# A change to a kernel

A Trainium2 kernel in raw Bass. Each change is traced through the code before it is run; then its result is given, and at the end why.

## The inputs

The reference program's inputs, by name, type and shape:

~~~text
L0_attn_hidden_states: float32 [2, 2048, 128]
L0_attn_rel_pos: float32 [1]
L0_attn_Wq: float32 [128, 128]
L0_attn_Wk: float32 [128, 128]
L0_attn_Wv: float32 [128, 128]
L0_attn_Wo: float32 [128, 128]
L0_ffn_Wg: float32 [128, 8]
L0_ffn_W1: float32 [8, 128, 256]
L0_ffn_W2: float32 [8, 256, 128]
~~~

## The kernel

This version passes the check below. Parts that the changes do not touch are left out, as marked.

~~~python
from contextlib import ExitStack
import concourse.bass as bass
from concourse import mybir
F32 = mybir.dt.float32
F32R = mybir.dt.float32r
U32 = mybir.dt.uint32
ALU = mybir.AluOpType
ACT = mybir.ActivationFunctionType
AX_X = mybir.AxisListType.X
P = 128
HEADS = 8
DH = P // HEADS
CHUNK = 64
PAIRS = HEADS // 2
PW = 2 * DH
TILE = 512
GROUPS = TILE // P
CHUNKS = TILE // CHUNK
EXPERTS = 8
HIDDEN = 256
HALVES = HIDDEN // P
LN_EPS = 1e-5
TOP_EPS = 1e-8
BIG = 3.4028234e38
PARTS = 4
DMA = 16
C_IDENT = 0
C_DECAY = C_IDENT + P
C_DQ = C_DECAY + HEADS * CHUNK
C_DK = C_DQ + CHUNK
C_EVEN = C_DK + P
C_ODD = C_EVEN + 1
C_DS = C_ODD + 1
C_SMASK = C_DS + 1
C_LOW = C_SMASK + PW
C_HIGH = C_LOW + 8
C_IOTA = C_HIGH + 8
C_MHALF = C_IOTA + EXPERTS
C_HALF = C_MHALF + GROUPS
C_ALL = C_HALF + GROUPS * 2
class Tile:
    def __init__(self, pair, k, first):
        self.pair, self.k, self.first = pair, k, first
        self.index = pair * 2 + k
        self.parity = k % 2
        self.exists = first >= 0
    def back(self, n):
        return Tile(self.pair, self.k - n, self.first - n)
    def count(self, per_tile, n=None):
        return self.pair * (2 * per_tile) + (self.k * per_tile + (per_tile if n is None else n))
    def count2(self, per_tile):
        return self.pair * per_tile + (self.k // 2 + 1) * per_tile
def tile(n):
    return Tile(n // 2, n % 2, n)
NONE = Tile(0, -9, -9)
def build(nc, x, wq, wk, wv, wo, wg, w1, w2, constants, scratch, out):
# ... lines 57 to 62 left out
    with ExitStack() as ctx:
        def sb(name, shape, dt=F32):
            return ctx.enter_context(nc.sbuf_tensor(name, shape, dt))
        def sem(name):
            return ctx.enter_context(nc.semaphore(name))
        cst = sb("cst", [P, C_ALL])
        w_attn = sb("w_attn", [P, 4, P])
# ... lines 70 to 79 left out
        rstd = sb("rstd", [P, 2, GROUPS])
        xn1 = sb("xn1", [P, GROUPS, P])
        xn1_t = sb("xn1_t", [P, TILE])
        q_m = sb("q_m", [P, 2, TILE])
        q_d = sb("q_d", [P, TILE])
        k_t = sb("k_t", [P, TILE])
        k_d = sb("k_d", [P, GROUPS, P])
        v_z = sb("v_z", [P, GROUPS * PAIRS, 4, DH])
        attn = sb("attn", [P, PAIRS, GROUPS, 2, CHUNK])
        state = sb("state", [P, CHUNKS + 1, PW])
        state_m = sb("state_m", [P, CHUNKS, PW])
        o_t = sb("o_t", [P, GROUPS, 2, CHUNK])
        x2 = sb("x2", [P, 2, GROUPS, P])
        xn2 = sb("xn2", [P, GROUPS, P])
        x_hi = sb("x_hi", [P, 2, TILE], F32R)
        x_lo = sb("x_lo", [P, 2, TILE], F32R)
        top = sb("top", [P, GROUPS])
        logits = sb("logits", [P, GROUPS, EXPERTS])
# ... lines 98 to 110 left out
        scale = sb("scale", [P, 2, EXPERTS, TILE])
# ... lines 112 to 114 left out
        act_f = sb("act_f", [P, 2, HALVES, TILE])
        act_hi = sb("act_hi", [P, 4, HALVES, TILE], F32R)
        act_lo = sb("act_lo", [P, 4, HALVES, TILE], F32R)
        y_t = sb("y_t", [P, GROUPS, P])
        out_sb = sb("out_sb", [P, GROUPS, P])
        h_ps = ctx.enter_context(nc.psum_tensor("h_ps", [P, 2, HALVES, TILE], F32))
        y_ps = ctx.enter_context(nc.psum_tensor("y_ps", [P, TILE], F32))
        bank = [ctx.enter_context(nc.psum_tensor(f"bank{i}", [P, TILE], F32)) for i in range(3)]
        score_bank = (bank[0], bank[1], bank[2], bank[0])
        chunk_bank = (bank[1], bank[2])
        first_loaded = sem("first_loaded")
        w1_loaded, w2_loaded, wg_loaded = sem("w1_loaded"), sem("w2_loaded"), sem("wg_loaded")
        hi_split, lo_split = sem("hi_split"), sem("lo_split")
        zeroed = sem("zeroed")
        x_loaded = [sem(f"x_loaded{i}") for i in range(2)]
        norm_step = [sem(f"norm_step{i}") for i in range(2)]
        variance_ready = [sem(f"variance_ready{i}") for i in range(2)]
        rstd_ready = [sem(f"rstd_ready{i}") for i in range(2)]
        xn1_ready = sem("xn1_ready")
        t1_done = sem("t1_done")
        xn1_t_ready = sem("xn1_t_ready")
        q_done, k_done, v_done, kt_done = sem("q_done"), sem("k_done"), sem("v_done"), sem("kt_done")
        q_m_ready = sem("q_m_ready")
        q_d_ready = sem("q_d_ready")
        k_t_ready = sem("k_t_ready")
        k_d_ready = sem("k_d_ready")
        v_z_ready = sem("v_z_ready")
        qk_done = sem("qk_done")
        attn_ready = sem("attn_ready")
        u_done = sem("u_done")
        state_step = sem("state_step")
        state_ready = sem("state_ready")
        av_done = sem("av_done")
        o_t_ready = sem("o_t_ready")
        wo_done = sem("wo_done")
        x2_ready = sem("x2_ready")
# ... lines 151 to 160 left out
        combine_ready = sem("combine_ready")
        root_ready = sem("root_ready")
        root_t_done = sem("root_t_done")
        root_t_ready = sem("root_t_ready")
# ... lines 165 to 179 left out
        ROUTER_STEPS = 9
        ident = cst[:, C_IDENT:C_IDENT + P]
        def wait_apart(eng, semaphore, value):
            eng.wait_ge(semaphore, value)
            eng.sem_inc(passed[eng.engine], 1)
        def chunk_of(ap, c):
            return ap[..., CHUNK * c:CHUNK * (c + 1)]
        def ring(t, e, n):
            return (EXPERTS * t.parity + e) % n
        def steps(eng, run):
            run(NONE, tile(0))
            run(tile(0), tile(1))
            if LOOP:
                with eng.Fori(0, (tiles - 2) // 2) as pair:
                    run(Tile(pair, 1, 1), Tile(pair, 2, 2))
                    run(Tile(pair, 2, 2), Tile(pair, 3, 3))
            else:
                for n in range(1, tiles - 1):
                    run(tile(n), tile(n + 1))
            run(tile(tiles - 1), NONE)
            run(tile(tiles), NONE)
        block = ctx.enter_context(nc.Block())
        @block.sync
        def _(sp):
            sp.dma_start(x_in[:, 0], x_t[0]).then_inc(x_loaded[0], DMA)
            sp.dma_start(cst[:], constants).then_inc(first_loaded, DMA)
            for n, w in enumerate((wq, wk, wv, wo)):
                sp.dma_start(w_attn[:, n], w).then_inc(first_loaded, DMA)
            sp.dma_start(x_in[:, 1], x_t[1]).then_inc(x_loaded[1], DMA)
            sp.sem_inc(out_free, DMA)
            def scales(t):
                wait_apart(sp, root_t_ready, t.count(1))
                if t.back(2).exists:
                    for j in range(PARTS):
                        sp.wait_ge(scale_loaded[t.parity][j], t.back(2).count2(DMA))
                sp.dma_start(scratch[t.parity].rearrange("(r p) -> r p", p=P), combine_t[:]).then_inc(root_stored, DMA)
                wait_apart(sp, root_stored, t.count(DMA))
                if t.back(2).exists:
                    sp.wait_ge(act_s_ready, t.back(2).count(EXPERTS))
                for j in range(PARTS):
                    part = slice(j * row // PARTS, (j + 1) * row // PARTS)
                    sp.dma_start(scale[:, t.parity].rearrange("p e n -> p (e n)")[:, part],
                                 scratch[t.parity, part].partition_broadcast(P)).then_inc(scale_loaded[t.parity][j], DMA)
            def load(t):
                wait_apart(sp, x2_ready, t.back(2).count(1))
                sp.dma_start(x_in[:, t.parity], x_t[bass.ds(t.index, 1)].rearrange("a p g d -> p (a g) d")
                             ).then_inc(x_loaded[t.parity], DMA)
            def store(t):
                wait_apart(sp, out_ready, t.count(1))
                sp.dma_start(out_t[bass.ds(t.index, 1)].rearrange("a p g d -> p (a g) d"), out_sb[:]
                             ).then_inc(out_free, DMA)
            def both(t):
                scales(t)
                load(Tile(t.pair, t.k + 2, t.first + 2))
                if t.back(1).exists:
                    store(t.back(1))
            both(tile(0))
            both(tile(1))
            if LOOP:
                with sp.Fori(1, tiles // 2 - 1) as pair:
                    both(Tile(pair, 0, 2))
                    both(Tile(pair, 1, 3))
            else:
                for n in range(2, tiles - 2):
                    both(tile(n))
            for n in range(tiles - 2, tiles):
                scales(tile(n))
                store(tile(n - 1))
            store(tile(tiles - 1))
            sp.wait_ge(out_free, DMA * (tiles + 1))
        @block.tensor
        def _(pe):
            def keep_warm(n):
                for _ in range(n):
                    pe.matmul(h_ps[:, 0, 0, 0:256], zeros[:, 0:P], zeros[:], start=True, stop=True)
# ... lines 255 to 294 left out
            def project_qk(a):
                pe.wait_ge(xn1_t_ready, a.count(1))
                if a.back(1).exists:
                    pe.wait_ge(x_lo_ready, a.back(1).count(1))
                pe.matmul(bank[1][:], w_attn[:, 0], xn1_t[:], start=True, stop=True).then_inc(q_done, 1)
                if a.back(1).exists:
                    pe.wait_ge(logits_ready, a.back(1).count(1))
                pe.matmul(bank[2][:], w_attn[:, 1], xn1_t[:], start=True, stop=True).then_inc(k_done, 1)
            def project_v(a):
                for g in range(GROUPS):
                    last = pe.matmul(bank[0][:, P * g:P * (g + 1)], xn1_t[:, P * g:P * (g + 1)], w_attn[:, 2],
                                     start=True, stop=True)
                last.then_inc(v_done, 1)
            def transpose_k(a):
                pe.wait_ge(q_d_ready, a.count(1))
                pe.wait_ge(k_t_ready, a.count(1))
                for g in range(GROUPS):
                    last = pe.transpose(bank[1][:, P * g:P * (g + 1)], k_t[:, P * g:P * (g + 1)], ident)
                last.then_inc(kt_done, 1)
            def scores(a, pair, f):
                if pair == 0:
                    pe.wait_ge(v_z_ready, a.count(1))
                if pair == 1:
                    pe.wait_ge(k_d_ready, a.count(1))
                if pair == 2 and f.exists:
                    pe.wait_ge(root_t_ready, f.count(1))
                if pair == 3:
                    pe.wait_ge(attn_ready, a.count(PAIRS, 1))
                b = score_bank[pair]
                rows = slice(PW * pair, PW * (pair + 1))
                for g in range(GROUPS):
                    for c in range(2):
                        last = pe.matmul(b[CHUNK * c:CHUNK * (c + 1), P * g:P * (g + 1)],
                                         chunk_of(k_t[rows], 2 * g + c), chunk_of(q_m[rows], 2 * g + c),
                                         start=(g == 0), stop=(g == GROUPS - 1), skip_group_check=True)
                last.then_inc(qk_done, 1)
            def state_updates(a):
                wait_apart(pe, attn_ready, a.count(PAIRS, 3))
                for g in range(GROUPS):
                    for pair in range(PAIRS):
                        for c in range(2):
                            rows = slice(CHUNK * c, CHUNK * (c + 1))
                            cols = slice(PW * pair, PW * (pair + 1))
                            last = pe.matmul(chunk_bank[c][cols, PW * g:PW * (g + 1)], k_d[rows, g, cols],
                                             v_z[rows, PAIRS * g + pair, ::3], start=(g == 0),
                                             stop=(g == GROUPS - 1), skip_group_check=True)
                last.then_inc(u_done, 1)
            def outputs(a, groups):
                if 0 in groups:
                    pe.wait_ge(attn_ready, a.count(PAIRS))
                    wait_apart(pe, state_ready, a.count(1))
                for g in groups:
                    for j in range(2):
                        for pair in range(PAIRS):
                            for c in range(2):
                                rows = slice(CHUNK * c, CHUNK * (c + 1))
                                pe.matmul(chunk_bank[c][PW * pair:PW * (pair + 1), CHUNK * g:CHUNK * (g + 1)],
                                          v_z[rows, PAIRS * g + pair, 2 * j:2 * j + 2], attn[rows, pair, g, j],
                                          start=(g == 0 and j == 0), stop=False, skip_group_check=True)
                for g in groups:
                    for c in range(2):
                        for pair in range(PAIRS):
                            rows = slice(PW * pair, PW * (pair + 1))
                            last = pe.matmul(chunk_bank[c][rows, CHUNK * g:CHUNK * (g + 1)], state_m[rows, 2 * g + c],
                                             chunk_of(q_d[rows], 2 * g + c), start=False,
                                             stop=(g == GROUPS - 1), skip_group_check=True)
                if GROUPS - 1 in groups:
                    last.then_inc(av_done, 1)
            def project_out(a, p):
                if p.exists:
                    pe.wait_ge(out_ready, p.count(1))
                pe.wait_ge(o_t_ready, a.count(1))
                for g in range(GROUPS):
                    last = pe.matmul(bank[0][:, P * g:P * (g + 1)], o_t[:, g], w_attn[:, 3], start=True, stop=True)
                last.then_inc(wo_done, 1)
            def transpose_xn2(a):
                pe.wait_ge(xn2_ready, a.count(1))
                for g in range(GROUPS):
                    last = pe.transpose(bank[1][:, P * g:P * (g + 1)], xn2[:, g], ident)
                last.then_inc(t2_done, 1)
            def route(a):
                if a.first == 0:
                    pe.wait_ge(hi_split, 2)
                    pe.wait_ge(lo_split, 2)
                pe.wait_ge(x_hi_ready, a.count(1))
                pe.wait_ge(x_lo_ready, a.count(1))
                for g in range(GROUPS):
                    o = bank[2][:, EXPERTS * g:EXPERTS * (g + 1)]
                    hi, lo = (part[:, a.parity, P * g:P * (g + 1)] for part in (x_hi, x_lo))
                    pe.matmul(o, lo, wg_hi[:], start=True, stop=False)
                    pe.matmul(o, hi, wg_lo[:], start=False, stop=False)
                    last = pe.matmul(o, hi, wg_hi[:], start=False, stop=True)
                last.then_inc(router_done, 1)
            def transpose_roots(f):
                pe.wait_ge(combine_ready, f.count(1))
                pe.transpose(bank[2][0:EXPERTS * GROUPS, 0:P], combine_r[:].rearrange("p e g -> p (e g)"), ident
                             ).then_inc(root_t_done, 1)
            def transpose_y(p, a):
                if not p.exists:
                    return
                if a.exists:
                    pe.wait_ge(attn_ready, a.count(PAIRS))
                elif p.first == tiles - 2:
                    pe.wait_ge(x2_ready, tiles)
                else:
                    pe.wait_ge(out_ready, p.back(1).count(1))
                pe.wait_ge(y_t_ready, p.count(1))
                for g in range(GROUPS):
                    last = pe.transpose(bank[0][:, P * g:P * (g + 1)], y_t[:, g], ident)
                last.then_inc(yt_done, 1)
            def run(f, a):
                p = f.back(1)
                on = f.exists and f.first < tiles
                def expert(do, n):
                    if n >= 0 and on:
                        do(f, n)
                    if n < 0 and p.exists:
                        do(p, EXPERTS + n)
                def w2_slot(n):
                    if n % EXPERTS:
                        expert(w2_low, n - 1)
                    expert(w2_high, n)
                def warm(n):
                    if not f.exists:
                        keep_warm(n)
# ... lines 420 to 429 left out
                    project_v(a)
                w2_slot(-3)
                if a.exists:
                    transpose_k(a)
                expert(w1_product, 0)
                if on:
                    transpose_roots(f)
                if a.exists:
                    scores(a, 0, f)
                    scores(a, 1, f)
# ... lines 440 to 450 left out
                transpose_y(p, a)
                w2_slot(0)
                if a.exists:
                    outputs(a, (0, 1))
                expert(w1_product, 3)
                if a.exists:
                    outputs(a, (2, 3))
                warm(WARM[2])
                w2_slot(1)
                if a.exists:
# ... lines 461 to 468 left out
                warm(WARM[4])
            pe.wait_ge(zeroed, 1)
            keep_warm(WARM[5])
            pe.wait_ge(first_loaded, 5 * DMA)
            steps(pe, run)
        @block.vector
        def _(dve):
# ... lines 476 to 492 left out
            def statistics_x(a):
                dve.wait_ge(x_loaded[a.parity], a.count2(DMA))
                norm_statistics(a, 0, x_in[:, a.parity])
            def normalise_x(a):
                if a.back(1).exists:
                    dve.wait_ge(t1_done, a.back(1).count(1))
                normalise(a, 0, x_in[:, a.parity], xn1, xn1_ready)
            def scale_h(t, e):
                if e % (EXPERTS // PARTS) == 0:
                    dve.wait_ge(scale_loaded[t.parity][e // (EXPERTS // PARTS)], t.count2(DMA))
                dve.wait_ge(h_done, t.count(EXPERTS, e + 1))
                if EXPERTS * t.first + e >= 2:
                    dve.wait_ge(act_f_ready, t.count(EXPERTS, e - 1))
                nc.vector.scalar_tensor_tensor(
                    out=act_s[:, ring(t, e, 2)], in0=h_ps[:, ring(t, e, 2)], scalar=0.0,
                    in1=scale[:, t.parity, e].unsqueeze(1).to_broadcast([P, HALVES, TILE]),
                    op0=ALU.max, op1=ALU.mult).then_inc(act_s_ready, 1)
            def decay_q(a):
                dve.wait_ge(q_m_ready, a.count(1))
                if a.back(1).exists:
                    dve.wait_ge(av_done, a.back(1).count(1))
                nc.vector.tensor_tensor(
                    q_d[:].rearrange("p (c i) -> p c i", i=CHUNK), bank[1][:].rearrange("p (c i) -> p c i", i=CHUNK),
                    cst[:, C_DQ:C_DQ + CHUNK].unsqueeze(1).to_broadcast([P, CHUNKS, CHUNK]), ALU.mult
                ).then_inc(q_d_ready, 1)
            def low(t, e):
                dve.wait_ge(act_f_ready, t.count(EXPERTS, e + 1))
                if EXPERTS * t.first + e >= 4:
                    dve.wait_ge(y_done, t.count(EXPERTS, e - 3))
                nc.vector.tensor_tensor(act_lo[:, ring(t, e, 4), 1], act_f[:, ring(t, e, 2), 1],
                                        act_hi[:, ring(t, e, 4), 1].bitcast(F32), ALU.subtract
                                        ).then_inc(act_lo2_ready, 1)
            def copy_v(a):
                dve.wait_ge(v_done, a.count(1))
                nc.vector.tensor_copy(v_z[:, :, ::3], bank[0][:].rearrange("p (n h d) -> p n h d", h=2, d=DH)
                                      ).then_inc(v_z_ready, 1)
            def decay_k(a):
                dve.wait_ge(kt_done, a.count(1))
                nc.vector.tensor_tensor(
                    k_d[:], bank[1][:].rearrange("p (g d) -> p g d", d=P),
                    cst[:, C_DK:C_DK + P].unsqueeze(1).to_broadcast([P, GROUPS, P]), ALU.mult
                ).then_inc(k_d_ready, 1)
            def decay_scores(a, pair):
                dve.wait_ge(qk_done, a.count(PAIRS, pair + 1))
                table = cst[:, C_DECAY + P * pair:C_DECAY + P * (pair + 1)]
                nc.vector.tensor_tensor(
                    attn[:, pair].rearrange("p g j i -> p g (j i)"),
                    score_bank[pair][:].rearrange("p (g n) -> p g n", n=P),
                    table.unsqueeze(1).to_broadcast([P, GROUPS, P]), ALU.mult).then_inc(attn_ready, 1)
            def scan_states(a):
                if a.back(1).exists:
                    dve.wait_ge(state_step, a.back(1).count(CHUNKS + 1))
                else:
                    dve.wait_ge(zeroed, 3)
                nc.vector.tensor_scalar(state[:, 0], state[:, CHUNKS], cst[:, bass.ds(a.index + C_LOW, 1)],
                                        cst[:, bass.ds(a.index + C_HIGH, 1)], ALU.max, ALU.min
                                        ).then_inc(state_step, 1)
                dve.wait_ge(u_done, a.count(1))
                for c in range(CHUNKS):
                    dve.wait_ge(state_step, a.count(CHUNKS + 1, c + 1))
                    nc.vector.scalar_tensor_tensor(
                        out=state[:, c + 1], in0=state[:, c], scalar=cst[:, C_DS:C_DS + 1],
                        in1=chunk_bank[c % 2][:, PW * (c // 2):PW * (c // 2 + 1)], op0=ALU.mult, op1=ALU.add
                    ).then_inc(state_step, 1)
                dve.wait_ge(state_step, a.count(CHUNKS + 1))
                nc.vector.tensor_tensor(
                    state_m[:], state[:, 0:CHUNKS],
                    cst[:, C_SMASK:C_SMASK + PW].unsqueeze(1).to_broadcast([P, CHUNKS, PW]), ALU.mult
                ).then_inc(state_ready, 1)
            def add_attention(a):
                dve.wait_ge(wo_done, a.count(1))
                nc.vector.tensor_tensor(x2[:, a.parity], bank[0][:].rearrange("p (g d) -> p g d", d=P),
                                        x_in[:, a.parity], ALU.add).then_inc(x2_ready, 1)
                dve.wait_ge(x2_ready, a.count(1))
            def low_x(a):
                dve.wait_ge(x_hi_ready, a.count(1))
                nc.vector.tensor_tensor(x_lo[:, a.parity], bank[1][:], x_hi[:, a.parity].bitcast(F32), ALU.subtract
                                        ).then_inc(x_lo_ready, 1)
# ... lines 571 to 577 left out
            def by_expert(ap):
                return ap.unsqueeze(2).to_broadcast([P, GROUPS, EXPERTS])
            def choose(a):
                done = [0]
                def step(ins):
                    ins.then_inc(router_step, 1)
                    done[0] += 1
                def after(n):
                    dve.wait_ge(router_step, a.count(ROUTER_STEPS, n))
# ... lines 587 to 609 left out
                nc.vector.tensor_tensor(share[:], best[:, :, 0:2], r_denom[:].unsqueeze(2).to_broadcast([P, GROUPS, 2]),
                                        ALU.mult).then_inc(share_ready, 1)
                assert done[0] == ROUTER_STEPS - 1
            def spread_roots(a):
# ... lines 614 to 621 left out
                nc.vector.tensor_tensor(combine_r[:].rearrange("p e g -> p g e"), spread[:, 0], spread[:, 1],
                                        ALU.add).then_inc(combine_ready, 1)
            def add_experts(p):
                dve.wait_ge(yt_done, p.count(1))
                dve.wait_ge(out_free, p.count(DMA))
                nc.vector.tensor_tensor(out_sb[:], bank[0][:].rearrange("p (g d) -> p g d", d=P), x2[:, p.parity],
                                        ALU.add).then_inc(out_ready, 1)
            def run(f, a):
                p = f.back(1)
                on = f.exists and f.first < tiles
                def expert(do, n):
                    if n >= 0 and on:
                        do(f, n)
                    if n < 0 and p.exists:
                        do(p, EXPERTS + n)
# ... lines 637 to 687 left out
                expert(low, 3)
            nc.vector.memset(zeros[:], 0.0).then_inc(zeroed, 1)
            nc.vector.memset(v_z[:], 0.0).then_inc(zeroed, 1)
            nc.vector.memset(state[:, CHUNKS], 0.0).then_inc(zeroed, 1)
            dve.wait_ge(first_loaded, 5 * DMA)
            dve.wait_ge(zeroed, 3)
            steps(dve, run)
        @block.scalar
        def _(act):
            act.wait_ge(zeroed, 1)
            nc.scalar.activation(table_load[:], zeros[:, 0:1], ACT.Exp)
            act.wait_ge(first_loaded, 5 * DMA)
            act.dma_start(wg_in[:], wg).then_inc(wg_loaded, DMA)
            act.dma_start(w1_in[:], w1.rearrange("e d h -> d e h")).then_inc(w1_loaded, DMA)
            act.dma_start(w2_in[:], w2.rearrange("e (n h) d -> h (e n) d", h=P)).then_inc(w2_loaded, DMA)
            def square(t, e):
                act.wait_ge(act_s_ready, t.count(EXPERTS, e + 1))
                if EXPERTS * t.first + e >= 4:
                    act.wait_ge(y_done, t.count(EXPERTS, e - 3))
                nc.scalar.activation(act_hi[:, ring(t, e, 4)], act_s[:, ring(t, e, 2)], ACT.Square
                                     ).then_inc(act_hi_ready, 1)
                if EXPERTS * t.first + e >= 2:
                    act.wait_ge(act_lo1_ready, t.count(EXPERTS, e - 1))
                    act.wait_ge(act_lo2_ready, t.count(EXPERTS, e - 1))
                nc.scalar.activation(act_f[:, ring(t, e, 2)], act_s[:, ring(t, e, 2)], ACT.Square
                                     ).then_inc(act_f_ready, 1)
            def copy_xn1(a):
                act.wait_ge(t1_done, a.count(1))
                if a.back(1).exists:
                    act.wait_ge(v_done, a.back(1).count(1))
                nc.scalar.copy(xn1_t[:], bank[0][:]).then_inc(xn1_t_ready, 1)
            def mask_q(a):
                act.wait_ge(q_done, a.count(1))
                nc.scalar.activation(q_m[:, 0], bank[1][:], ACT.Copy, scale=cst[:, C_EVEN:C_EVEN + 1])
                nc.scalar.activation(q_m[:, 1], bank[1][:], ACT.Copy, scale=cst[:, C_ODD:C_ODD + 1]
                                     ).then_inc(q_m_ready, 1)
            def copy_k(a):
                act.wait_ge(k_done, a.count(1))
                nc.scalar.copy(k_t[:], bank[2][:]).then_inc(k_t_ready, 1)
            def copy_y(p):
                act.wait_ge(y_done, p.count(EXPERTS))
                if p.back(1).exists:
                    act.wait_ge(yt_done, p.back(1).count(1))
                nc.scalar.copy(y_t[:].rearrange("p g n -> p (g n)"), y_ps[:]).then_inc(y_t_ready, 1)
            def copy_o(a):
                act.wait_ge(av_done, a.count(1))
                for c in range(2):
                    last = nc.scalar.copy(o_t[:, :, c], chunk_bank[c][:, 0:TILE // 2].rearrange("p (g i) -> p g i", i=CHUNK))
                last.then_inc(o_t_ready, 1)
            def high_x(a):
                act.wait_ge(t2_done, a.count(1))
                if a.back(2).exists:
                    act.wait_ge(h_done, a.back(2).count(EXPERTS))
                nc.scalar.copy(x_hi[:, a.parity], bank[1][:]).then_inc(x_hi_ready, 1)
            def exponentiate(a):
                act.wait_ge(logits_ready, a.count(1))
                nc.scalar.activation(expd[:], logits[:], ACT.Exp).then_inc(expd_ready, 1)
            def high_weights(loaded, hi, whole):
                act.wait_ge(loaded, DMA)
                nc.scalar.copy(hi[:], whole[:]).then_inc(hi_split, 1)
            def copy_roots(a):
                act.wait_ge(root_t_done, a.count(1))
                if a.back(1).exists:
                    act.wait_ge(root_stored, a.back(1).count(DMA))
                nc.scalar.copy(combine_t[:], bank[2][0:EXPERTS * GROUPS, 0:P]).then_inc(root_t_ready, 1)
            def run(f, a):
                p = f.back(1)
                on = f.exists and f.first < tiles
                def expert(do, n):
                    if n >= 0 and on:
                        do(f, n)
                    if n < 0 and p.exists:
                        do(p, EXPERTS + n)
# ... lines 761 to 763 left out
                if on:
                    exponentiate(f)
                if a.exists:
                    mask_q(a)
                    copy_k(a)
                expert(square, -2)
                if on:
                    copy_roots(f)
                if a.exists and a.first == 0:
                    high_weights(w1_loaded, w1_hi, w1_in)
                    high_weights(wg_loaded, wg_hi, wg_in)
# ... lines 775 to 786 left out
                expert(square, 4)
            act.wait_ge(first_loaded, 5 * DMA)
            steps(act, run)
        @block.gpsimd
        def _(pool):
            def low(t, e):
                pool.wait_ge(act_f_ready, t.count(EXPERTS, e + 1))
                if EXPERTS * t.first + e >= 4:
                    pool.wait_ge(y_done, t.count(EXPERTS, e - 3))
                nc.gpsimd.tensor_tensor(act_lo[:, ring(t, e, 4), 0], act_f[:, ring(t, e, 2), 0],
                                        act_hi[:, ring(t, e, 4), 0].bitcast(F32), ALU.subtract
                                        ).then_inc(act_lo1_ready, 1)
            def root_variance(t, which):
                pool.wait_ge(variance_ready[which], t.count(1))
                nc.gpsimd.tensor_tensor(rstd[:, which], variance[:, which], cst[:, C_MHALF:C_MHALF + GROUPS], ALU.pow
                                        ).then_inc(rstd_ready[which], 1)
            def root_shares(t):
                pool.wait_ge(share_ready, t.count(1))
                nc.gpsimd.tensor_tensor(root[:].rearrange("p g n -> p (g n)"), share[:].rearrange("p g n -> p (g n)"),
                                        cst[:, C_HALF:C_HALF + GROUPS * 2], ALU.pow).then_inc(root_ready, 1)
            def split(hi, lo, whole, n):
                pool.wait_ge(hi_split, n)
                nc.gpsimd.tensor_tensor(lo[:], whole[:], hi[:].bitcast(F32), ALU.subtract).then_inc(lo_split, 1)
            def run(f, a):
                p = f.back(1)
                on = f.exists and f.first < tiles
                def expert(do, n):
                    if n >= 0 and on:
                        do(f, n)
                    if n < 0 and p.exists:
                        do(p, EXPERTS + n)
                if a.exists and a.first != 1:
                    root_variance(a, 0)
                expert(low, -4)
                expert(low, -3)
                if on:
                    root_shares(f)
                if a.exists and a.first == 0:
                    split(w1_hi, w1_lo, w1_in, 1)
                    split(wg_hi, wg_lo, wg_in, 2)
                    split(w2_hi, w2_lo, w2_in, 3)
                    root_variance(tile(1), 0)
                for e in range(-2, 3):
                    expert(low, e)
                if a.exists:
                    root_variance(a, 1)
                expert(low, 3)
            pool.wait_ge(first_loaded, 5 * DMA)
            steps(pool, run)
LOOP = True
WARM = (2,7,2,10,3,12)
def constant_table():
    import numpy as np
    gamma = 1.0 - np.exp2(-5.0 - np.arange(HEADS))
    i = np.arange(CHUNK)
    t = np.zeros((P, C_ALL), np.float64)
    t[:, C_IDENT:C_IDENT + P] = np.eye(P)
    diff = i[None, :] - i[:, None]
    decay = np.where(diff >= 0, gamma[:, None, None] ** np.maximum(diff, 0), 0.0) * DH ** -0.5
    t[:, C_DECAY:C_DECAY + HEADS * CHUNK] = np.tile(decay.transpose(1, 0, 2).reshape(CHUNK, -1), (2, 1))
    head = np.arange(P) // DH
    t[:, C_DQ:C_DQ + CHUNK] = gamma[head][:, None] ** (i[None, :] + 1) * DH ** -0.5
    t[:, C_DK:C_DK + P] = np.tile(gamma[head][None, :] ** (CHUNK - 1 - i[:, None]), (2, 1))
    t[:, C_EVEN] = head % 2 == 0
    t[:, C_ODD] = head % 2 == 1
    t[:, C_DS] = gamma[head] ** CHUNK
    t[:, C_SMASK:C_SMASK + PW] = (head % 2)[:, None] == (np.arange(PW) // DH)[None, :]
    fresh = np.arange(8) % 4 == 0
    t[:, C_LOW:C_LOW + 8] = np.where(fresh, 0.0, -BIG)
    t[:, C_HIGH:C_HIGH + 8] = np.where(fresh, 0.0, BIG)
    t[:, C_IOTA:C_IOTA + EXPERTS] = np.arange(EXPERTS)
    t[:, C_MHALF:C_MHALF + GROUPS] = -0.5
    t[:, C_HALF:C_HALF + GROUPS * 2] = 0.5
    return t.astype(np.float32)
def kernel(**inputs):
    import numpy as np
# ... lines 863 to 869 left out
    args = {k: nc.dram_tensor(k, a.shape, F32, kind="ExternalInput").ap() for k, a in arrays.items()}
    scratch = nc.dram_tensor("scratch", (2, EXPERTS * TILE), F32, kind="Internal").ap()
    out = nc.dram_tensor("out", arrays["x"].shape, F32, kind="ExternalOutput").ap()
# ... lines 873 to 876 left out
~~~

## The check

Each version is built for the chip and then run in the instruction-level simulator with its race detector on. The run must end, and the outputs must be finite and agree with the reference within bounds. A version can fail by a data race, a semaphore race, a deadlock, NaN or inf, wrong values, a read of memory that it has not written, or a refusal by the build. The simulator fills memory that was never written with NaN and refuses most reads of bytes that still belong to an earlier tile.

## Change 1, to the kernel above

~~~diff
--- before.py
+++ after.py
@@ -26,13 +26,12 @@
 DMA = 16
 C_IDENT = 0
 C_DECAY = C_IDENT + P
-C_DQ = C_DECAY + HEADS * CHUNK
+C_DQ = C_DECAY + PAIRS * CHUNK
 C_DK = C_DQ + CHUNK
-C_EVEN = C_DK + P
+C_EVEN = C_DK + P // 2
 C_ODD = C_EVEN + 1
 C_DS = C_ODD + 1
-C_SMASK = C_DS + 1
-C_LOW = C_SMASK + PW
+C_LOW = C_DS + 1
 C_HIGH = C_LOW + 8
 C_IOTA = C_HIGH + 8
 C_MHALF = C_IOTA + EXPERTS
@@ -80,15 +79,14 @@
         rstd = sb("rstd", [P, 2, GROUPS])
         xn1 = sb("xn1", [P, GROUPS, P])
         xn1_t = sb("xn1_t", [P, TILE])
-        q_m = sb("q_m", [P, 2, TILE])
+        q_t = sb("q_t", [P, TILE])
         q_d = sb("q_d", [P, TILE])
-        k_t = sb("k_t", [P, TILE])
-        k_d = sb("k_d", [P, GROUPS, P])
-        v_z = sb("v_z", [P, GROUPS * PAIRS, 4, DH])
-        attn = sb("attn", [P, PAIRS, GROUPS, 2, CHUNK])
+        k_m = sb("k_m", [P, 2, TILE])
+        k_z = sb("k_z", [P, CHUNKS, PAIRS, 2, DH])
+        v_z = sb("v_z", [P, CHUNKS, PAIRS, 2, DH])
+        attn = sb("attn", [P, PAIRS, CHUNKS, CHUNK])
         state = sb("state", [P, CHUNKS + 1, PW])
-        state_m = sb("state_m", [P, CHUNKS, PW])
-        o_t = sb("o_t", [P, GROUPS, 2, CHUNK])
+        o_t = sb("o_t", [P, TILE])
         x2 = sb("x2", [P, 2, GROUPS, P])
         xn2 = sb("xn2", [P, GROUPS, P])
         x_hi = sb("x_hi", [P, 2, TILE], F32R)
@@ -121,7 +119,6 @@
         y_ps = ctx.enter_context(nc.psum_tensor("y_ps", [P, TILE], F32))
         bank = [ctx.enter_context(nc.psum_tensor(f"bank{i}", [P, TILE], F32)) for i in range(3)]
         score_bank = (bank[0], bank[1], bank[2], bank[0])
-        chunk_bank = (bank[1], bank[2])
         first_loaded = sem("first_loaded")
         w1_loaded, w2_loaded, wg_loaded = sem("w1_loaded"), sem("w2_loaded"), sem("wg_loaded")
         hi_split, lo_split = sem("hi_split"), sem("lo_split")
@@ -133,17 +130,18 @@
         xn1_ready = sem("xn1_ready")
         t1_done = sem("t1_done")
         xn1_t_ready = sem("xn1_t_ready")
-        q_done, k_done, v_done, kt_done = sem("q_done"), sem("k_done"), sem("v_done"), sem("kt_done")
-        q_m_ready = sem("q_m_ready")
+        q_done, k_done = sem("q_done"), sem("k_done")
+        v_tok_done, k_tok_done = sem("v_tok_done"), sem("k_tok_done")
+        q_t_ready = sem("q_t_ready")
         q_d_ready = sem("q_d_ready")
-        k_t_ready = sem("k_t_ready")
-        k_d_ready = sem("k_d_ready")
-        v_z_ready = sem("v_z_ready")
+        k_m_ready = sem("k_m_ready")
+        k_z_ready = sem("k_z_ready")
+        v_even_ready = sem("v_even_ready")
+        v_odd_ready = sem("v_odd_ready")
         qk_done = sem("qk_done")
         attn_ready = sem("attn_ready")
         u_done = sem("u_done")
         state_step = sem("state_step")
-        state_ready = sem("state_ready")
         av_done = sem("av_done")
         o_t_ready = sem("o_t_ready")
         wo_done = sem("wo_done")
@@ -300,72 +298,67 @@
                 if a.back(1).exists:
                     pe.wait_ge(logits_ready, a.back(1).count(1))
                 pe.matmul(bank[2][:], w_attn[:, 1], xn1_t[:], start=True, stop=True).then_inc(k_done, 1)
+            def by_token(b, n, done):
+                for c in range(CHUNKS):
+                    for h in range(2):
+                        w = w_attn[:, n].rearrange("p (m h d) -> p m h d", h=2, d=DH)[:, :, h]
+                        last = pe.matmul(b[CHUNK * h:CHUNK * (h + 1), CHUNK * c:CHUNK * (c + 1)],
+                                         chunk_of(xn1_t, c), w, start=True, stop=True)
+                last.then_inc(done, 1)
             def project_v(a):
-                for g in range(GROUPS):
-                    last = pe.matmul(bank[0][:, P * g:P * (g + 1)], xn1_t[:, P * g:P * (g + 1)], w_attn[:, 2],
-                                     start=True, stop=True)
-                last.then_inc(v_done, 1)
-            def transpose_k(a):
+                by_token(bank[0], 2, v_tok_done)
+            def project_k(a):
                 pe.wait_ge(q_d_ready, a.count(1))
-                pe.wait_ge(k_t_ready, a.count(1))
-                for g in range(GROUPS):
-                    last = pe.transpose(bank[1][:, P * g:P * (g + 1)], k_t[:, P * g:P * (g + 1)], ident)
-                last.then_inc(kt_done, 1)
+                by_token(bank[1], 1, k_tok_done)
             def scores(a, pair, f):
                 if pair == 0:
-                    pe.wait_ge(v_z_ready, a.count(1))
+                    wait_apart(pe, k_m_ready, a.count(1))
+                    wait_apart(pe, v_even_ready, a.count(1))
+                    wait_apart(pe, v_odd_ready, a.count(1))
                 if pair == 1:
-                    pe.wait_ge(k_d_ready, a.count(1))
+                    wait_apart(pe, k_z_ready, a.count(1))
                 if pair == 2 and f.exists:
-                    pe.wait_ge(root_t_ready, f.count(1))
+                    wait_apart(pe, root_t_ready, f.count(1))
                 if pair == 3:
-                    pe.wait_ge(attn_ready, a.count(PAIRS, 1))
+                    wait_apart(pe, attn_ready, a.count(PAIRS, 1))
                 b = score_bank[pair]
                 rows = slice(PW * pair, PW * (pair + 1))
-                for g in range(GROUPS):
-                    for c in range(2):
-                        last = pe.matmul(b[CHUNK * c:CHUNK * (c + 1), P * g:P * (g + 1)],
-                                         chunk_of(k_t[rows], 2 * g + c), chunk_of(q_m[rows], 2 * g + c),
-                                         start=(g == 0), stop=(g == GROUPS - 1), skip_group_check=True)
+                for c in range(CHUNKS):
+                    for h in range(2):
+                        last = pe.matmul(b[CHUNK * h:CHUNK * (h + 1), CHUNK * c:CHUNK * (c + 1)],
+                                         chunk_of(k_m[rows, h], c), chunk_of(q_t[rows], c),
+                                         start=(c == 0), stop=(c == CHUNKS - 1), skip_group_check=True)
                 last.then_inc(qk_done, 1)
             def state_updates(a):
-                wait_apart(pe, attn_ready, a.count(PAIRS, 3))
-                for g in range(GROUPS):
+                wait_apart(pe, attn_ready, a.count(PAIRS, 2))
+                for c in range(CHUNKS):
                     for pair in range(PAIRS):
-                        for c in range(2):
-                            rows = slice(CHUNK * c, CHUNK * (c + 1))
-                            cols = slice(PW * pair, PW * (pair + 1))
-                            last = pe.matmul(chunk_bank[c][cols, PW * g:PW * (g + 1)], k_d[rows, g, cols],
-                                             v_z[rows, PAIRS * g + pair, ::3], start=(g == 0),
-                                             stop=(g == GROUPS - 1), skip_group_check=True)
+                        last = pe.matmul(bank[1][PW * pair:PW * (pair + 1), PW * c:PW * (c + 1)],
+                                         k_z[:, c, pair], v_z[:, c, pair], start=(c == 0),
+                                         stop=(c == CHUNKS - 1), skip_group_check=True)
                 last.then_inc(u_done, 1)
-            def outputs(a, groups):
-                if 0 in groups:
-                    pe.wait_ge(attn_ready, a.count(PAIRS))
-                    wait_apart(pe, state_ready, a.count(1))
-                for g in groups:
-                    for j in range(2):
-                        for pair in range(PAIRS):
-                            for c in range(2):
-                                rows = slice(CHUNK * c, CHUNK * (c + 1))
-                                pe.matmul(chunk_bank[c][PW * pair:PW * (pair + 1), CHUNK * g:CHUNK * (g + 1)],
-                                          v_z[rows, PAIRS * g + pair, 2 * j:2 * j + 2], attn[rows, pair, g, j],
-                                          start=(g == 0 and j == 0), stop=False, skip_group_check=True)
-                for g in groups:
-                    for c in range(2):
-                        for pair in range(PAIRS):
-                            rows = slice(PW * pair, PW * (pair + 1))
-                            last = pe.matmul(chunk_bank[c][rows, CHUNK * g:CHUNK * (g + 1)], state_m[rows, 2 * g + c],
-                                             chunk_of(q_d[rows], 2 * g + c), start=False,
-                                             stop=(g == GROUPS - 1), skip_group_check=True)
-                if GROUPS - 1 in groups:
-                    last.then_inc(av_done, 1)
+            def outputs_within(a):
+                wait_apart(pe, attn_ready, a.count(PAIRS))
+                for c in range(CHUNKS):
+                    for pair in range(PAIRS):
+                        pe.matmul(bank[2][PW * pair:PW * (pair + 1), CHUNK * c:CHUNK * (c + 1)],
+                                  v_z[:, c, pair], attn[:, pair, c], start=(c == 0), stop=False,
+                                  skip_group_check=True)
+            def outputs_across(a):
+                wait_apart(pe, state_step, a.count(CHUNKS + 1))
+                for c in range(CHUNKS):
+                    for pair in range(PAIRS):
+                        rows = slice(PW * pair, PW * (pair + 1))
+                        last = pe.matmul(bank[2][rows, CHUNK * c:CHUNK * (c + 1)], state[rows, c],
+                                         chunk_of(q_d[rows], c), start=False, stop=(c == CHUNKS - 1),
+                                         skip_group_check=True)
+                last.then_inc(av_done, 1)
             def project_out(a, p):
                 if p.exists:
                     pe.wait_ge(out_ready, p.count(1))
                 pe.wait_ge(o_t_ready, a.count(1))
                 for g in range(GROUPS):
-                    last = pe.matmul(bank[0][:, P * g:P * (g + 1)], o_t[:, g], w_attn[:, 3], start=True, stop=True)
+                    last = pe.matmul(bank[0][:, P * g:P * (g + 1)], o_t[:, P * g:P * (g + 1)], w_attn[:, 3], start=True, stop=True)
                 last.then_inc(wo_done, 1)
             def transpose_xn2(a):
                 pe.wait_ge(xn2_ready, a.count(1))
@@ -430,7 +423,7 @@
                     project_v(a)
                 w2_slot(-3)
                 if a.exists:
-                    transpose_k(a)
+                    project_k(a)
                 expert(w1_product, 0)
                 if on:
                     transpose_roots(f)
@@ -451,10 +444,10 @@
                 transpose_y(p, a)
                 w2_slot(0)
                 if a.exists:
-                    outputs(a, (0, 1))
+                    outputs_within(a)
                 expert(w1_product, 3)
                 if a.exists:
-                    outputs(a, (2, 3))
+                    outputs_across(a)
                 warm(WARM[2])
                 w2_slot(1)
                 if a.exists:
@@ -508,7 +501,7 @@
                     in1=scale[:, t.parity, e].unsqueeze(1).to_broadcast([P, HALVES, TILE]),
                     op0=ALU.max, op1=ALU.mult).then_inc(act_s_ready, 1)
             def decay_q(a):
-                dve.wait_ge(q_m_ready, a.count(1))
+                dve.wait_ge(q_t_ready, a.count(1))
                 if a.back(1).exists:
                     dve.wait_ge(av_done, a.back(1).count(1))
                 nc.vector.tensor_tensor(
@@ -523,27 +516,29 @@
                                         act_hi[:, ring(t, e, 4), 1].bitcast(F32), ALU.subtract
                                         ).then_inc(act_lo2_ready, 1)
             def copy_v(a):
-                dve.wait_ge(v_done, a.count(1))
-                nc.vector.tensor_copy(v_z[:, :, ::3], bank[0][:].rearrange("p (n h d) -> p n h d", h=2, d=DH)
-                                      ).then_inc(v_z_ready, 1)
+                dve.wait_ge(v_tok_done, a.count(1))
+                nc.vector.tensor_copy(v_z[0:CHUNK, :, :, 0].rearrange("p c m d -> p (c m) d"),
+                                      bank[0][0:CHUNK].rearrange("p (n d) -> p n d", d=DH)).then_inc(v_even_ready, 1)
             def decay_k(a):
-                dve.wait_ge(kt_done, a.count(1))
-                nc.vector.tensor_tensor(
-                    k_d[:], bank[1][:].rearrange("p (g d) -> p g d", d=P),
-                    cst[:, C_DK:C_DK + P].unsqueeze(1).to_broadcast([P, GROUPS, P]), ALU.mult
-                ).then_inc(k_d_ready, 1)
+                dve.wait_ge(k_tok_done, a.count(1))
+                for h in range(2):
+                    rows = slice(CHUNK * h, CHUNK * (h + 1))
+                    last = nc.vector.tensor_tensor(
+                        k_z[rows, :, :, h], bank[1][rows].rearrange("p (c m d) -> p c m d", m=PAIRS, d=DH),
+                        cst[rows, C_DK:C_DK + P // 2].rearrange("p (m d) -> p m d", d=DH).unsqueeze(1)
+                        .to_broadcast([CHUNK, CHUNKS, PAIRS, DH]), ALU.mult)
+                last.then_inc(k_z_ready, 1)
             def decay_scores(a, pair):
                 dve.wait_ge(qk_done, a.count(PAIRS, pair + 1))
-                table = cst[:, C_DECAY + P * pair:C_DECAY + P * (pair + 1)]
+                table = cst[:, C_DECAY + CHUNK * pair:C_DECAY + CHUNK * (pair + 1)]
                 nc.vector.tensor_tensor(
-                    attn[:, pair].rearrange("p g j i -> p g (j i)"),
-                    score_bank[pair][:].rearrange("p (g n) -> p g n", n=P),
-                    table.unsqueeze(1).to_broadcast([P, GROUPS, P]), ALU.mult).then_inc(attn_ready, 1)
+                    attn[:, pair], score_bank[pair][:].rearrange("p (c i) -> p c i", i=CHUNK),
+                    table.unsqueeze(1).to_broadcast([P, CHUNKS, CHUNK]), ALU.mult).then_inc(attn_ready, 1)
             def scan_states(a):
                 if a.back(1).exists:
                     dve.wait_ge(state_step, a.back(1).count(CHUNKS + 1))
                 else:
-                    dve.wait_ge(zeroed, 3)
+                    dve.wait_ge(zeroed, 4)
                 nc.vector.tensor_scalar(state[:, 0], state[:, CHUNKS], cst[:, bass.ds(a.index + C_LOW, 1)],
                                         cst[:, bass.ds(a.index + C_HIGH, 1)], ALU.max, ALU.min
                                         ).then_inc(state_step, 1)
@@ -552,13 +547,8 @@
                     dve.wait_ge(state_step, a.count(CHUNKS + 1, c + 1))
                     nc.vector.scalar_tensor_tensor(
                         out=state[:, c + 1], in0=state[:, c], scalar=cst[:, C_DS:C_DS + 1],
-                        in1=chunk_bank[c % 2][:, PW * (c // 2):PW * (c // 2 + 1)], op0=ALU.mult, op1=ALU.add
+                        in1=bank[1][:, PW * c:PW * (c + 1)], op0=ALU.mult, op1=ALU.add
                     ).then_inc(state_step, 1)
-                dve.wait_ge(state_step, a.count(CHUNKS + 1))
-                nc.vector.tensor_tensor(
-                    state_m[:], state[:, 0:CHUNKS],
-                    cst[:, C_SMASK:C_SMASK + PW].unsqueeze(1).to_broadcast([P, CHUNKS, PW]), ALU.mult
-                ).then_inc(state_ready, 1)
             def add_attention(a):
                 dve.wait_ge(wo_done, a.count(1))
                 nc.vector.tensor_tensor(x2[:, a.parity], bank[0][:].rearrange("p (g d) -> p g d", d=P),
@@ -688,9 +678,10 @@
                 expert(low, 3)
             nc.vector.memset(zeros[:], 0.0).then_inc(zeroed, 1)
             nc.vector.memset(v_z[:], 0.0).then_inc(zeroed, 1)
+            nc.vector.memset(k_z[:], 0.0).then_inc(zeroed, 1)
             nc.vector.memset(state[:, CHUNKS], 0.0).then_inc(zeroed, 1)
             dve.wait_ge(first_loaded, 5 * DMA)
-            dve.wait_ge(zeroed, 3)
+            dve.wait_ge(zeroed, 4)
             steps(dve, run)
         @block.scalar
         def _(act):
@@ -714,16 +705,22 @@
             def copy_xn1(a):
                 act.wait_ge(t1_done, a.count(1))
                 if a.back(1).exists:
-                    act.wait_ge(v_done, a.back(1).count(1))
+                    act.wait_ge(k_tok_done, a.back(1).count(1))
                 nc.scalar.copy(xn1_t[:], bank[0][:]).then_inc(xn1_t_ready, 1)
-            def mask_q(a):
+            def copy_q(a):
                 act.wait_ge(q_done, a.count(1))
-                nc.scalar.activation(q_m[:, 0], bank[1][:], ACT.Copy, scale=cst[:, C_EVEN:C_EVEN + 1])
-                nc.scalar.activation(q_m[:, 1], bank[1][:], ACT.Copy, scale=cst[:, C_ODD:C_ODD + 1]
-                                     ).then_inc(q_m_ready, 1)
-            def copy_k(a):
+                nc.scalar.copy(q_t[:], bank[1][:]).then_inc(q_t_ready, 1)
+            def mask_k(a):
                 act.wait_ge(k_done, a.count(1))
-                nc.scalar.copy(k_t[:], bank[2][:]).then_inc(k_t_ready, 1)
+                nc.scalar.activation(k_m[:, 0], bank[2][:], ACT.Copy, scale=cst[:, C_EVEN:C_EVEN + 1])
+                nc.scalar.activation(k_m[:, 1], bank[2][:], ACT.Copy, scale=cst[:, C_ODD:C_ODD + 1]
+                                     ).then_inc(k_m_ready, 1)
+            def copy_v(a):
+                act.wait_ge(v_tok_done, a.count(1))
+                if a.first == 0:
+                    act.wait_ge(zeroed, 4)
+                nc.scalar.copy(v_z[CHUNK:P, :, :, 1].rearrange("p c m d -> p (c m) d"),
+                               bank[0][CHUNK:P].rearrange("p (n d) -> p n d", d=DH)).then_inc(v_odd_ready, 1)
             def copy_y(p):
                 act.wait_ge(y_done, p.count(EXPERTS))
                 if p.back(1).exists:
@@ -731,9 +728,7 @@
                 nc.scalar.copy(y_t[:].rearrange("p g n -> p (g n)"), y_ps[:]).then_inc(y_t_ready, 1)
             def copy_o(a):
                 act.wait_ge(av_done, a.count(1))
-                for c in range(2):
-                    last = nc.scalar.copy(o_t[:, :, c], chunk_bank[c][:, 0:TILE // 2].rearrange("p (g i) -> p g i", i=CHUNK))
-                last.then_inc(o_t_ready, 1)
+                nc.scalar.copy(o_t[:], bank[2][:]).then_inc(o_t_ready, 1)
             def high_x(a):
                 act.wait_ge(t2_done, a.count(1))
                 if a.back(2).exists:
@@ -764,8 +759,9 @@
                 if on:
                     exponentiate(f)
                 if a.exists:
-                    mask_q(a)
-                    copy_k(a)
+                    copy_q(a)
+                    mask_k(a)
+                    copy_v(a)
                 expert(square, -2)
                 if on:
                     copy_roots(f)
@@ -843,14 +839,15 @@
     t[:, C_IDENT:C_IDENT + P] = np.eye(P)
     diff = i[None, :] - i[:, None]
     decay = np.where(diff >= 0, gamma[:, None, None] ** np.maximum(diff, 0), 0.0) * DH ** -0.5
-    t[:, C_DECAY:C_DECAY + HEADS * CHUNK] = np.tile(decay.transpose(1, 0, 2).reshape(CHUNK, -1), (2, 1))
+    by_parity = decay.reshape(PAIRS, 2, CHUNK, CHUNK).transpose(1, 2, 0, 3)
+    t[:, C_DECAY:C_DECAY + PAIRS * CHUNK] = by_parity.reshape(P, -1)
     head = np.arange(P) // DH
     t[:, C_DQ:C_DQ + CHUNK] = gamma[head][:, None] ** (i[None, :] + 1) * DH ** -0.5
-    t[:, C_DK:C_DK + P] = np.tile(gamma[head][None, :] ** (CHUNK - 1 - i[:, None]), (2, 1))
+    decay_k = (gamma[:, None] ** (CHUNK - 1 - i[None, :])).reshape(PAIRS, 2, CHUNK).transpose(1, 2, 0)
+    t[:, C_DK:C_DK + P // 2] = np.repeat(decay_k.reshape(P, PAIRS), DH, axis=1)
     t[:, C_EVEN] = head % 2 == 0
     t[:, C_ODD] = head % 2 == 1
     t[:, C_DS] = gamma[head] ** CHUNK
-    t[:, C_SMASK:C_SMASK + PW] = (head % 2)[:, None] == (np.arange(PW) // DH)[None, :]
     fresh = np.arange(8) % 4 == 0
     t[:, C_LOW:C_LOW + 8] = np.where(fresh, 0.0, -BIG)
     t[:, C_HIGH:C_HIGH + 8] = np.where(fresh, 0.0, BIG)
~~~

### Trace

1. Hunks, in order.
   - Constants: `C_DECAY` region 512→256 columns, `C_DK` region 128→64, `C_SMASK` gone.
   - Buffers: `q_m`→`q_t` [P,512]; `k_t`→`k_m` [P,2,512]; `k_d`→`k_z`; `v_z` and `attn` reshaped; `state_m` gone; `o_t` flat.
   - `chunk_bank` gone.
   - Semaphores: `v_tok_done`, `k_tok_done`, `q_t_ready`, `k_m_ready`, `k_z_ready`, `v_even_ready`, `v_odd_ready` come in; `v_done`, `kt_done`, `q_m_ready`, `k_t_ready`, `k_d_ready`, `v_z_ready`, `state_ready` go.
   - TensorE: `by_token`; `project_k` replaces `transpose_k`; new `scores` and `state_updates` (bank 1); `outputs_within` and `outputs_across` (bank 2).
   - VectorE: `copy_v` on the lower half, `decay_k` in two halves, new tables, `scan_states` reads bank 1, a fourth memset.
   - ScalarE: `copy_q`, `mask_k`, `copy_v` on the upper half, one-piece `copy_o`.
   - Host tables regrouped by head parity.

2. Are the tables and layouts consistent? `by_token` puts head 2m+h, token i of chunk c at partition 64h+i, column 64c+16m+d. `copy_v` reads n=4c+m and writes `v_z[64h+i,c,m,h,d]`. The merge `(c m)` is regular, since the c step 128 equals 4·32. `by_parity` becomes [h, j, pair, i], so row 64h+j, column 64·pair+i matches `scores`. `decay_k` becomes [h, j, pair] repeated 16 times, matching column 16m+d. The values agree.

3. Does dropping the state mask change numbers? `k_z[:, c, pair]` is [128,32], with nonzeros only where partition half equals h; the same holds for `v_z`. Their product is block diagonal, so `state` carries exact zeros across heads. `state[:, c]`, read at c=0..7, is the state before chunk c. The mask is unnecessary.

4. PSUM flags. In `scores`, c=0,h=0 clears quadrants 0 and 1, and c=0,h=1 clears 2 and 3; c=7 adds to no older columns. `state_updates` clears quadrant `pair` once, at c=0. `outputs_within` does likewise in bank 2. `outputs_across` has `start=False` and adds on columns already written. The zero region in the Trainium skill's PSUM page is bank × written quadrants, so no partial sum is lost. `by_token` starts every matmul, but nothing accumulates there.

5. Operand rules. `decay_k` has patterns [64,8,4,16], three free dims, within the three-dimensional form of the tensor-tensor instruction; one input is PSUM and one SBUF. Starts are 0 and 64. `k_m[rows,h]` and `q_t[rows]` share start 32·pair. The two `copy_v` instructions read bank 0 on disjoint quadrants, which the PSUM page permits concurrently.

6. First writes and zeros. The memsets now reach `zeroed` = 4: zeros, `v_z`, `k_z`, `state`. VectorE waits for 4 before `steps`. ScalarE's `copy_v` waits for 4 at `a.first == 0`. Unfilled halves of `v_z` and `k_z` therefore hold zeros, not NaN.

7. Reuse across tiles. Can `scan_states(a)` overwrite `state[:,0]` while `outputs_across(a-1)` reads it? Its u_done wait needs `attn_ready`, so `decay_scores(a,0)` and `(a,1)` must come earlier on VectorE. Those wait for `qk_done` of tile a, which TensorE raises after the earlier outputs; matmuls complete in program order. That settles `state`. `q_t`, `k_m`, `k_z` and `v_z` are likewise rewritten only after a later TensorE completion. `copy_xn1` waits for `k_tok_done`, the last reader of `xn1_t`.

8. Bank 0 and bank 1 turnover. `project_v` follows `xn1_t_ready`. `scores` 0 waits for both v copies. `scores` 3 waits for the first decay. `project_k` overwrites bank 1 after `q_d_ready`; `decay_q` itself waits for `q_t_ready`, so both q readers are finished. `scores` 1 waits for `k_z_ready`. `state_updates` waits for two decays, covering bank 1. Each reader is covered.

9. Bank 2 turnover. Writers in TensorE order are the k projection, `transpose_roots(f)` on `[0:32, 0:128]`, `scores` 2, and the outputs. The k projection's reader is now ScalarE's `mask_k`, two instructions over all of `bank[2][:]`. Does `transpose_roots` wait for them? Formerly `transpose_k` held `pe.wait_ge(k_t_ready, a.count(1))`, and that stood before `transpose_roots` in `run`. The replacement `project_k` waits only for `q_d_ready`. The first wait for `k_m_ready` is in `scores(a, 0, f)`, placed after `transpose_roots`.

10. Could `q_d_ready` imply it? `copy_q` increments `q_t_ready`, then `mask_k` is issued on the same engine; `decay_q` proceeds after `copy_q` alone. No order follows.

11. Could `combine_ready` imply it? Its source is `spread_roots` on VectorE, fed by `root_shares` on GpSimd after `low(-4)` and `low(-3)`, which need squares of experts 4 and 5. On ScalarE the signals after `mask_k` begin with `k_m_ready`, `v_odd_ready`, then `square(-2)`, expert 6. GpSimd's `low(-2)` comes after `root_shares`, so it gives nothing. `scale_h(f,0)` does wait for expert 6's `act_f_ready`, but it needs scales loaded from these same roots, so it is later. `scale_h(p,7)` needs only `act_f_ready` count 6, expert 5.

12. One route stays unseen: VectorE's `low(p,6)`, if placed before `spread_roots(f)`, would pass the order on. VectorE's `run` body and `w1_product` are left out, so that cannot be closed from the printed lines. The printed waits supply no edge.

13. Trip by hand: `run(tile(0), tile(1))`, f=0, a=1. TensorE writes k of tile 1 to bank 2, passes `q_d_ready` ≥ 2, runs `project_k`, `w1_product(0,0)`, then passes `combine_ready` ≥ 1 and writes bank 2 quadrant 0. ScalarE may still be in `mask_k(1)`, since no wait names it; p does not exist here (`tile(0).back(1)` has first −1), so even `low(p,6)` and `square(p,6)` do not run. This corrects step 12: on this trip the expert-6 route is absent. The remaining printed signals after `mask_k` are `k_m_ready`, taken in `scores`, and `v_odd_ready`, also taken there. Then `copy_roots(0)` waits for the transpose itself. `square(0,0)` onward needs the scales of these roots. The weight splits follow only for `a.first == 0`.

14. Bank 2, remaining. `scores` 2 has `root_t_ready` and `k_m_ready`; `outputs_within` has all four decays; `copy_o` has `av_done`. These close.

15. Weighing: layouts, tables, zero fill and other banks close. The removed `k_t_ready` wait leaves `transpose_roots` and `mask_k` unordered on bank 2, quadrant 0, first met at f=0, a=1. A lucky timing would keep the values right, but a detector of unordered accesses should report it. The forecast is a data race, with the left-out VectorE order as the main doubt.

Verdict before the run: it fails with a data race (chance of passing: 29 in 100).

### Result

The version failed with a data race.

~~~text
PsumBankConflict: PSUM bank conflict (core 0): PE WRITE(bank2) and the earlier Activation READ(bank2) both use PSUM bank 7, partitions 0-31, and nothing orders them: the earlier instruction is Activation instruction #19 and engine PE is only synchronized with Activation instructions through #17.
Prior Instruction I-2729 : ACT Activation out=[dt.float32@k_m_set+512:[[1024, 128], [1, 512]]] in=[dt.float32@bank2_set:[[512, 128], [1, 512]], 0, dt.float32@cst_set+513:[[551, 128], [1, 1]], 0] func=ActivationFunctionType.Copy  update:S[k_m_ready]++1
Current Instruction I-546 :  PE Matmult wait:S[combine_ready]>=1 out=[dt.float32@bank2_set:[[512, 32], [1, 128]]] in=[dt.float32@cst_set:[[551, 128], [1, 128]], dt.float32@combine_r_set:[[32, 128], [1, 32]]] start_tensor_calc=True stop_tensor_calc=True is_transpose=True tile_size=(128, 32) tile_position=(0, 0)  update:S[root_t_done]++1
~~~

## Trying a fix

Step 9 found it: the PE write waiting on `combine_ready` is `transpose_roots`, and Activation #19 is the `mask_k` half that increments `k_m_ready`; they meet in bank 7, partitions 0-31. Restoring the lost wait inside `project_k` orders both halves of `mask_k` before it.

~~~diff
--- before.py
+++ after.py
@@ -310,4 +310,5 @@
             def project_k(a):
                 pe.wait_ge(q_d_ready, a.count(1))
+                pe.wait_ge(k_m_ready, a.count(1))
                 by_token(bank[1], 1, k_tok_done)
             def scores(a, pair, f):
~~~

`project_k` stands before `transpose_roots` in `run`, so the wait covers every trip that has a new k projection. `mask_k` needs only `k_done`, raised earlier by TensorE, and `copy_k` stood at the same place before, so no deadlock is expected. The count matches the later wait in `scores`. The main remaining risk is a second race, hidden so far, that involves left-out lines; the printed waits on banks 0, 1 and 2 close. Chance of passing: 85 in 100.

The patched version passed the check.

The pass confirms that the printed race is gone; the patched version was not run on a chip.

The patch cures the fault but orders more than needed: `project_k` and `w1_product` also wait for `mask_k`, which the reported race does not ask for. A wait directly before `transpose_roots(f)`, under `a.exists`, would order the same pair.

"`mask_k` needs only `k_done`" is too narrow, since ScalarE issues `copy_q`, which waits for `q_done`, first. That all banks "close" partly guesses at left-out lines.

## Why change 1 failed

Two engines that touch one PSUM bank and quadrant need an order between them; the check's message applies that rule, and the Trainium skill's PSUM page agrees. Before the change, `transpose_k` gave it through `k_t_ready`.

On the chip, by that page, a TensorE write overlapping a ScalarE read there raises `PSUM_COLLISION`, and the read mostly gets wrong data. An early transpose could also replace k values not yet read.

The trace in hindsight. Steps 9, 10 and 13 decided it, and the message shows the trip of step 13.

Step 9 is incomplete where it says "Writers in TensorE order are the k projection, `transpose_roots(f)` on `[0:32, 0:128]`, `scores` 2, and the outputs": `route` also writes `bank[2][:, EXPERTS * g:EXPERTS * (g + 1)]`, and step 14's list of what remains omits it too. The verdict does not depend on it.

Step 12 left VectorE's `run` body and `w1_product` open, and step 15 the VectorE order. The result settles that, at f=0, nothing unseen ordered the pair; for later tiles it shows nothing. The pass of the patched version does not show it either, since its wait covers every tile.

To carry over. When a change replaces a reader of a PSUM bank or drops a wait for one, check that every later access by another engine to the same bank and quadrant is ordered after the new reader. The order may come from a wait that covers the reader's own increment, or from a wait on a signal that is itself ordered after the reader.
